# A change to a kernel

A Trainium2 kernel in raw Bass. Each change is traced through the code before it is run; then its result is given, and at the end why.

## The inputs

The reference program's inputs, by name, type and shape:

~~~text
L0_attn_x: float32 [16, 256, 128]
L0_attn_mask: int32 [4, 256]
L0_attn_Wq: float32 [128, 128]
L0_attn_bq: float32 [128]
L0_attn_Wk: float32 [128, 128]
L0_attn_bk: float32 [128]
L0_attn_Wv: float32 [128, 128]
L0_attn_bv: float32 [128]
L0_attn_Wo: float32 [128, 128]
L0_attn_bo: float32 [128]
L0_ffn_w_router: float32 [16, 128]
L0_ffn_gate_up_proj: float32 [16, 128, 512]
L0_ffn_down_proj: float32 [16, 256, 128]
L0_ffn_w_gate: float32 [256, 128]
L0_ffn_w_up: float32 [256, 128]
L0_ffn_w_down: float32 [128, 256]
~~~

## The kernel

This version passes the check below. Parts that the changes do not touch are left out, as marked.

~~~python
from contextlib import ExitStack
import concourse.bass as bass
from concourse import mybir
F32 = mybir.dt.float32
BF16 = mybir.dt.bfloat16
I32 = mybir.dt.int32
U32 = mybir.dt.uint32
ALU = mybir.AluOpType
ACT = mybir.ActivationFunctionType
AX = mybir.AxisListType.X
P = 128
EPS = 1e-5
EPS_DEN = 1e-6
RSQRT_MAGIC = float(0x5F3759DF)
def live(index, count):
    return not isinstance(index, int) or 0 <= index < count
def at_least(eng, sem, count):
    if not isinstance(count, int) or count > 0:
        eng.wait_ge(sem, count)
def run_steps(eng, body, first, lo, hi, last, unroll):
    assert (hi - lo) % unroll == 0
    for s in range(first, lo):
        body(s, s % unroll)
    with eng.Fori(0, (hi - lo) // unroll) as i:
        for u in range(lo, lo + unroll):
            body(i * unroll + u, u % unroll)
    for s in range(hi, last):
        body(s, s % unroll)
def run_quads(eng, body, first, lo, hi, last):
    assert (hi - lo) % 2 == 0
    for q in range(first, lo):
        for k in range(4):
            body(q, k)
    with eng.Fori(0, (hi - lo) // 2) as i:
        for q in range(lo, lo + 2):
            for k in range(4):
                body(i * 2 + q, k)
    for q in range(hi, last):
        for k in range(4):
            body(q, k)
def tiles(first, count=1):
    return bass.ds(first, count) if not isinstance(first, int) else slice(first, first + count)
def flat(ap):
    return ap.rearrange("p a b -> p (a b)")
class Series:
    def __init__(self, eng, sem, base):
        self.eng, self.sem, self.count = eng, sem, base
    def done(self, ins):
        ins.then_inc(self.sem, 1)
        self.count = self.count + 1
    def wait(self):
        at_least(self.eng, self.sem, self.count)
def rstd_steps(nc, series, st, width, scratch, rs, nm):
    mean_even, sq_even, mean_odd, sq_odd = st[1], st[2], st[4], st[5]
    ve, y, t, mean2 = scratch
    tensor, scalar, fused = nc.vector.tensor_tensor, nc.vector.tensor_scalar, nc.vector.scalar_tensor_tensor
    series.wait()
    yield series.done(tensor(t, mean_even, mean_odd, ALU.subtract))
    yield series.done(tensor(ve, sq_even, sq_odd, ALU.add))
    yield series.done(tensor(mean2, mean_even, mean_odd, ALU.add))
    series.wait()
    yield series.done(scalar(ve, ve, 1.0 / width, EPS, ALU.mult, ALU.add))
    yield series.done(fused(out=t, in0=t, scalar=0.25, in1=t, op0=ALU.mult, op1=ALU.mult))
    series.wait()
    yield series.done(tensor(ve, ve, t, ALU.add))
    series.wait()
    yield series.done(scalar(t.bitcast(I32), ve.bitcast(I32), 1, None, ALU.logical_shift_right))
    series.wait()
    yield series.done(scalar(y.bitcast(I32), t.bitcast(I32), -1.0, RSQRT_MAGIC, ALU.mult, ALU.add))
    for k in range(3):
        series.wait()
        yield series.done(tensor(t, y, y, ALU.mult))
        series.wait()
        yield series.done(fused(out=t, in0=t, scalar=-0.5, in1=ve, op0=ALU.mult, op1=ALU.mult))
        series.wait()
        yield series.done(fused(out=rs if k == 2 else y, in0=t, scalar=1.5, in1=y, op0=ALU.add, op1=ALU.mult))
    series.wait()
    yield fused(out=nm, in0=mean2, scalar=-0.5, in1=rs, op0=ALU.mult, op1=ALU.mult)
RSTD_STEPS = 17
ALLOC_STEPS = 18
def finish(steps):
    for ins in steps:
        pass
    return ins
def build(nc, x, wq, wk, wv, wo, bq, bk, bv, bo, w_router_t, gate_up, down, w_gate_t, w_up_t, w_down_t, out):
    B, S, D = x.shape
    NH = 16
    HD = D // NH
    E = w_router_t.shape[1]
    F = w_gate_t.shape[1]
    FC = F // P
    NTOK = B * S
    NT = NTOK // P
    TPB = S // P
    ST = (NTOK + E * (P - 1)) // P
    GT = 4
    NG = NT // GT
    QUADS = -(-ST // 4)
    GD = GT * D
    KVW = NH * HD * HD
    assert D == P and TPB == 2 and NT % GT == 0
    RW = 2 * D + 4
    SCALE, SHIFT, TOKEN = 2 * D, 2 * D + 1, 2 * D + 2
    x_dram = x.rearrange("b s d -> (b s) d").rearrange("(t p) d -> p t d", p=P)
    out_rows = out.rearrange("b s d -> (b s) d")
    sorted_rows = nc.dram_tensor("sorted_rows", (ST * P, RW), F32, kind="Internal").ap()
    sorted_tiles = sorted_rows.rearrange("(j p) d -> p j d", p=P)
    cleared_rows = sorted_rows.rearrange("(p j) d -> p j d", p=P)
    with ExitStack() as ctx:
        def sb(name, shape, dt=F32):
            return ctx.enter_context(nc.sbuf_tensor(name, shape, dt))
        def sem(name):
            return ctx.enter_context(nc.semaphore(name))
        col_index = sb("col_index", [P, P])
        row_index = sb("row_index", [P, 1])
        row_start = sb("row_start", [P, 1])
        ident = sb("ident", [P, P])
        upto = sb("upto", [P, P])
        ones = sb("ones", [P, P])
        before_bf = sb("before_bf", [P, P], BF16)
        ones_bf = sb("ones_bf", [P, P], BF16)
        from_last = sb("from_last", [P, E])
        wait_taker = sb("wait_taker", [P, 1])
        w_qkv = sb("w_qkv", [P, 3 * D])
        w_o = sb("w_o", [P, D])
        w_r = sb("w_r", [P, E])
        w_g = sb("w_g", [P, F])
        w_u = sb("w_u", [P, F])
        w_d = sb("w_d", [P, FC, D])
        w_exp = sb("w_exp", [P, E, 2 * F])
        w_exp_down = sb("w_exp_down", [P, E, FC, D])
        bias = sb("bias", [P, 4 * D])
# ... lines 133 to 136 left out
        stats = sb("stats", [P, NT, 6])
        rs1 = sb("rs1", [P, NT])
        nm1 = sb("nm1", [P, NT])
        scratch1 = sb("scratch1", [P, 4, NT])
        xn = sb("xn", [P, 2, D])
        xnT = sb("xnT", [P, 2, D])
        ex = sb("ex", [P, 2, 2 * D])
        rl = sb("rl", [P, 2, 2 * D])
        qk = sb("qk", [P, 4, 2 * D])
        vv = sb("vv", [P, 2, D])
        kv = sb("kv", [P, 4, KVW])
        zq = sb("zq", [P, D])
        den = sb("den", [P, NH])
        rden = sb("rden", [P, NH])
        prod = sb("prod", [P, KVW])
        num = sb("num", [P, D])
        att = sb("att", [P, 2, D])
        attT = sb("attT", [P, D])
        rstd2 = sb("rstd2", [P, 2, GT * (NG + 1)])
# ... lines 156 to 200 left out
        bank = [ctx.enter_context(nc.psum_tensor(f"bank{i}", [P, 512], F32)) for i in range(8)]
        CHUNKS = [(0, 4), (4, 12), (12, NT)]
# ... lines 203 to 207 left out
        s_iota = sem("indices_written")
# ... lines 209 to 213 left out
        s_xn = sem("xn_ready")
        s_xn_t = sem("xn_transposed")
        s_xnT = sem("xnT_ready")
        s_qkv = sem("qkv_projected")
        s_elu = sem("elu_halves_ready")
        s_v = sem("v_ready")
        s_qk = sem("qk_ready")
        s_kv = sem("kv_ready")
        s_z = sem("z_summed")
        s_s = sem("state_summed")
        s_chain = sem("attention_steps")
        s_att = sem("att_ready")
        s_att_t = sem("att_transposed")
        s_attT = sem("attT_ready")
        s_y = sem("y_projected")
        s_y_out = sem("y_stored")
        s_series2 = sem("norm_steps2")
        s_norm2 = sem("norms2_ready")
        s_x1 = sem("residual_added")
# ... lines 233 to 263 left out
        s_he = sem("expert_h_ready")
        s_de = sem("expert_down")
        s_sum = sem("ffn_summed")
        s_stats3 = sem("ffn_stats_ready")
        s_series3 = sem("norm_steps3")
        s_yn = sem("ffn_normed")
        s_fin = sem("output_ready")
        s_fin_last = sem("last_outputs_ready")
        s_out = sem("output_stored")
        CH = 6
        SN = RSTD_STEPS + 1
        SQ = RSTD_STEPS + 1
        ADDED_BY_POOL = 4 * (QUADS - 2)
        ps_qkv = [bank[0], bank[1]]
        ps_s = [(bank[2], bank[3]), (bank[4], bank[5])]
        ps_xT, ps_o = bank[6], bank[7]
        ps_t2, ps_r, ps_y2, ps_rank = bank[6], bank[0], bank[1], bank[7]
        ps_g, ps_u = [bank[2], bank[3]], [bank[4], bank[5]]
        ps_gue, ps_ye, ps_xs = [bank[2], bank[3]], [bank[0], bank[1]], bank[6]
# ... lines 283 to 285 left out
        def _(sp):
            for c, (t0, t1) in enumerate(CHUNKS):
                sp.dma_start(rows[:, t0:t1, 0:D], x_dram[:, t0:t1, :]).then_inc(s_x[c], 16)
                if c == 0:
                    for n, w in enumerate((wq, wk, wv)):
                        sp.dma_start(w_qkv[:, n * D:(n + 1) * D], w).then_inc(s_w, 16)
                    sp.dma_start(w_o[:], wo).then_inc(s_w, 16)
            sp.dma_start(w_r[:], w_router_t).then_inc(s_w2, 16)
            sp.dma_start(w_g[:], w_gate_t).then_inc(s_w2, 16)
            sp.dma_start(w_u[:], w_up_t).then_inc(s_w2, 16)
            sp.dma_start(w_d[:], w_down_t.rearrange("(c f) h -> f c h", f=P)).then_inc(s_w2, 16)
            sp.wait_ge(s_zero, 1)
            for j in range(0, ST, ST - NT):
                n = min(ST - NT, ST - j)
                sp.dma_start(cleared_rows[:, j:j + n, :], rows[:, NT:NT + n, :]).then_inc(s_cleared, 16)
            for e in range(0, E, 4):
                sp.dma_start(w_exp[:, e:e + 4, :],
                             gate_up[e:e + 4].rearrange("e h f -> h e f")).then_inc(s_wexp, 16)
                for c in range(FC):
                    sp.dma_start(w_exp_down[:, e:e + 4, c, :],
                                 down[e:e + 4, c * P:(c + 1) * P].rearrange("e f h -> f e h")).then_inc(s_wexp, 16)
            sp.wait_ge(s_scattered, 16 * NT)
            quads = [(q, min(q + 4, ST)) for q in range(0, ST, 4)]
            for n, (j0, j1) in enumerate(quads):
                if n >= 4:
                    sp.wait_ge(s_quad[n % 4], 16 * (n // 4))
                    sp.sem_inc(s_loaded, 1)
                sp.dma_start(rows[:, j0:j1, :], sorted_tiles[:, j0:j1, :]).then_inc(s_quad[n % 4], 16)
            for n in range(len(quads), len(quads) + 4):
                sp.wait_ge(s_quad[n % 4], 16 * (n // 4))
                sp.sem_inc(s_loaded, 1)
        @block.gpsimd
        def _(pool):
            for n, b in enumerate((bq, bk, bv, bo)):
                pool.dma_start(bias[:, n * D:(n + 1) * D],
                               b.rearrange("(o d) -> o d", o=1).to_broadcast([P, D])).then_inc(s_bias, 16)
            whole = dict(allow_small_or_imprecise_dtypes=True)
            nc.gpsimd.iota(col_index[:], [[1, P]], 0, 0, **whole).then_inc(s_iota, 1)
            nc.gpsimd.iota(row_index[:], [[0, 1]], 0, 1, **whole).then_inc(s_iota, 1)
            nc.gpsimd.iota(row_start[:], [[0, 1]], 0, P, **whole).then_inc(s_iota, 1)
            nc.gpsimd.memset(rows[:, NT:ST, :], 0.0).then_inc(s_zero, 1)
            nc.gpsimd.iota(rows[:, 0:NT, TOKEN], [[-P, NT]], NTOK, -1, **whole)
            nc.gpsimd.memset(rows[:, 0:NT, TOKEN + 1], 0.0)
            def step1(t, u):
                pool.wait_ge(s_qk, t + 1)
                pool.wait_ge(s_v, t + 1)
                at_least(pool, s_s, t - 2)
                k = qk[:, u, D:2 * D].rearrange("p (h o d) -> p h o d", h=NH, o=1).to_broadcast([P, NH, HD, HD])
                v = vv[:, u % 2, :].rearrange("p (h m o) -> p h m o", h=NH, o=1).to_broadcast([P, NH, HD, HD])
                nc.gpsimd.tensor_tensor(kv[:, u, :].rearrange("p (h m d) -> p h m d", h=NH, m=HD),
                                        k, v, ALU.mult).then_inc(s_kv, 1)
            run_steps(pool, step1, 0, 4, NT, NT, 4)
            for g in range(NG):
                u = g % 2
                own = slice(GT * g, GT * (g + 1))
                pool.wait_ge(s_tanh, g + 1)
                nc.gpsimd.tensor_scalar(score[:, u, :], half_tanh[:], 0.5, 0.5,
                                        ALU.mult, ALU.add).then_inc(s_score, 1)
                pool.wait_ge(s_score, g + 1)
                pos = slice(GT * (g + 1), GT * (g + 2))
                nc.gpsimd.tensor_tensor(rows[:, own, SCALE], rstd2[:, 0, pos], score[:, u, :],
                                        ALU.mult).then_inc(s_scale, 1)
                nc.gpsimd.tensor_tensor(rows[:, own, SHIFT], nmean2[:, 0, pos], score[:, u, :],
                                        ALU.mult).then_inc(s_scale, 1)
                pool.wait_ge(s_scale, 2 * g + 2)
                pool.wait_ge(s_sh_out, g + 1)
                pool.wait_ge(s_slot, g + 1)
                if g == 0:
                    pool.wait_ge(s_cleared, 16 * len(range(0, ST, ST - NT)))
                for t in range(GT * g, GT * (g + 1)):
                    nc.gpsimd.indirect_dma_start(
                        out=sorted_rows, out_offset=bass.IndirectOffsetOnAxis(ap=slot_i[:, t:t + 1], axis=0),
                        in_=rows[:, t, :], in_offset=None).then_inc(s_scattered, 16)
            for j in range(ST + 1):
                if j < ADDED_BY_POOL:
                    r = flat(rows[:, j:j + 1, 0:D])
                    pool.wait_ge(s_yn, j + 1)
                    nc.gpsimd.tensor_tensor(r, r, yn[:, j % 4, :], ALU.add).then_inc(s_fin, 1)
                if j > 0:
                    if j <= ADDED_BY_POOL:
                        pool.wait_ge(s_fin, j)
                    else:
                        pool.wait_ge(s_fin_last, j - ADDED_BY_POOL)
                    nc.gpsimd.indirect_dma_start(
                        out=out_rows, out_offset=bass.IndirectOffsetOnAxis(ap=token_i[:, j - 1:j], axis=0),
                        in_=rows[:, j - 1, 0:D], in_offset=None,
                        bounds_check=NTOK - 1, oob_is_err=False).then_inc(s_out, 16)
            pool.wait_ge(s_out, 16 * ST)
        @block.scalar
        def _(act):
            def step1(t, u):
                if live(t + 4, NT):
                    at = t + 4
                    act.wait_ge(s_norm1, len(CHUNKS) if not isinstance(t, int) else
                                1 + max(c for c, (t0, _) in enumerate(CHUNKS) if t0 <= at))
                    at_least(act, s_xn_t, t + 3)
                    nc.scalar.activation(xn[:, u % 2, :], flat(rows[:, tiles(at), 0:D]), ACT.Identity,
                                         bias=nm1[:, tiles(at)], scale=rs1[:, tiles(at)]).then_inc(s_xn, 1)
                if live(t + 3, NT):
                    act.wait_ge(s_xn_t, t + 4)
                    at_least(act, s_qkv, t + 2)
                    nc.scalar.copy(xnT[:, (u + 3) % 2, :], ps_xT[:, 0:D]).then_inc(s_xnT, 1)
                if live(t - 1, NT):
                    act.wait_ge(s_att_t, t)
                    at_least(act, s_y, t - 1)
                    nc.scalar.copy(attT[:], ps_o[:, 0:D]).then_inc(s_attT, 1)
                if live(t + 2, NT):
                    act.wait_ge(s_qkv, t + 3)
                    at_least(act, s_qk, t + 1)
                    nc.scalar.activation(ex[:, u % 2, :], ps_qkv[u % 2][:, 0:2 * D], ACT.Exp).then_inc(s_elu, 1)
                    nc.scalar.activation(rl[:, u % 2, :], ps_qkv[u % 2][:, 0:2 * D], ACT.Relu).then_inc(s_elu, 1)
                    at_least(act, s_kv, t + 1)
                    nc.scalar.copy(vv[:, u % 2, :], ps_qkv[u % 2][:, 2 * D:3 * D]).then_inc(s_v, 1)
                if live(t - 1, NT):
                    act.wait_ge(s_y, t)
                    nc.scalar.copy(flat(rows[:, tiles(t - 1), D:2 * D]), ps_o[:, D:2 * D]).then_inc(s_y_out, 1)
            def step2(s, u):
                if live(s, NG):
                    for f in range(FC):
                        act.wait_ge(s_gu, 2 * s + 1 + f)
                        at_least(act, s_h, 2 * s - 1 + f)
                        nc.scalar.activation(silu_g[:, f, :], ps_g[f][:], ACT.Silu).then_inc(s_silu, 1)
                if live(s + 1, NG):
                    act.wait_ge(s_xm_t, s + 2)
                    at_least(act, s_logit, s)
                    nc.scalar.copy(xmT[:, (u + 1) % 2, :], ps_t2[:]).then_inc(s_xmT, 1)
                if live(s + 3, NG):
                    act.wait_ge(s_norm2, s + 4)
                    for k in range(GT):
                        c = tiles(GT * (s + 3) + k)
                        ins = nc.scalar.activation(
                            ya[:, (u + 1) % 2, k * D:(k + 1) * D], flat(rows[:, c, D:2 * D]),
                            ACT.Identity, bias=nmean2[:, 1, c], scale=rstd2[:, 1, c])
                    ins.then_inc(s_ya, 1)
                if live(s + 2, NG):
                    act.wait_ge(s_norm2, s + 4)
                    at_least(act, s_xm_t, s + 1)
                    for k in range(GT):
                        c = tiles(GT * (s + 3) + k)
                        ins = nc.scalar.activation(
                            xm[:, u % 2, k * D:(k + 1) * D], flat(rows[:, tiles(GT * (s + 2) + k), 0:D]),
                            ACT.Identity, bias=nmean2[:, 0, c], scale=rstd2[:, 0, c])
                    ins.then_inc(s_xm, 1)
                if live(s, NG):
                    act.wait_ge(s_top, s + 1)
                    at_least(act, s_score, s)
                    nc.scalar.activation(half_tanh[:], top[:, u, :], ACT.Tanh, scale=0.5).then_inc(s_tanh, 1)
                    act.wait_ge(s_sh, s + 1)
                    nc.scalar.copy(rows[:, tiles(GT * s, GT), D:2 * D],
                                   ps_y2[:].rearrange("p (t d) -> p t d", d=D)).then_inc(s_sh_out, 1)
# ... lines 436 to 443 left out
            def step3(q, u):
# ... lines 445 to 454 left out
                if live(j + 3, ST):
                    act.wait_ge(s_xs_t, j + 4)
                    at_least(act, s_gue, j + 2)
                    nc.scalar.copy(xsT[:, (u + 1) % 2, :], ps_xs[:, 0:D]).then_inc(s_xsT, 1)
                if live(j + 2, ST):
                    act.wait_ge(s_gue, j + 3)
                    at_least(act, s_he, j + 1)
                    nc.scalar.activation(silu_e[:, u % 2, :], ps_gue[u % 2][:, 0:F], ACT.Silu).then_inc(s_silue, 1)
                if live(j + 4, ST):
                    nc.scalar.copy(w_now[:, u % 2, :], flat(w_exp[:, bass.ds(e, 1), :])).then_inc(s_wn, 1)
            run_quads(act, step3, -1, 1, 9, 12)
        @block.vector
        def _(dve):
            setup = Series(dve, s_setup, 0)
            dve.wait_ge(s_iota, 2)
            nc.vector.tensor_scalar(ident[:], col_index[:], row_index[:], None, ALU.is_equal).then_inc(s_const, 1)
            def norm_chunk(c):
                t0, t1 = CHUNKS[c]
                r = slice(t0, t1)
                dve.wait_ge(s_x[c], 16)
                for t in range(t0, t1):
                    ins = nc.vector.bn_stats(stats[:, t, :], rows[:, t, 0:D])
                setup.done(ins)
                return rstd_steps(nc, setup, [stats[:, r, n] for n in range(6)], D,
                                  [scratch1[:, n, r] for n in range(4)], rs1[:, r], nm1[:, r])
            first = norm_chunk(0)
            next(first), next(first), next(first)
            nc.vector.memset(ones[:], 1.0).then_inc(s_const, 1)
            next(first)
            nc.vector.memset(ones_bf[:], 1.0).then_inc(s_const, 1)
            next(first)
            setup.done(nc.vector.memset(bias_rows[:], 0.0))
            next(first), next(first)
            nc.vector.tensor_scalar(upto[:], col_index[:], row_index[:], None, ALU.is_ge).then_inc(s_const, 1)
            finish(first).then_inc(s_norm1, 1)
            nc.vector.tensor_scalar(before_bf[:], col_index[:], row_index[:], None, ALU.is_gt).then_inc(s_const, 1)
            nc.vector.tensor_scalar(from_last[:], col_index[:, 0:E], -1.0, float(E),
                                    ALU.mult, ALU.add).then_inc(s_const, 1)
            nc.vector.memset(taken[:, 1, :], 0.0)
            nc.vector.memset(room[:, 1, :], 0.0)
            nc.vector.memset(shift[:, 1, :], 0.0)
            nc.vector.memset(ends[:, 1, :], 0.0).then_inc(s_const, 1)
            dve.wait_ge(s_bias, 64)
            for n in range(3):
                src = bias if n == 0 else bias_left
                setup.done(nc.vector.tensor_copy(bias_part[:, n, :], src[:]))
                setup.wait()
                nc.vector.tensor_copy(bias_rows[32 * n:32 * n + 1, :],
                                      bias_part[32 * n:32 * n + 1, n, :]).then_inc(s_const, 1)
                if n < 2:
                    setup.done(nc.vector.tensor_tensor(bias_left[:], src[:], bias_part[:, n, :], ALU.subtract))
                    setup.wait()
            def step1(t, u):
                if live(t, NT):
                    dve.wait_ge(s_z, t + 1)
                    at_least(dve, s_chain, CH * t)
                    q = qk[:, u, 0:D]
                    nc.vector.tensor_tensor(zq[:], ps_qkv[u % 2][:, 3 * D:4 * D], q, ALU.mult).then_inc(s_chain, 1)
                if live(t + 1, NT):
                    dve.wait_ge(s_elu, 2 * (t + 2))
                    n = (u + 1) % 4
                    nc.vector.scalar_tensor_tensor(out=qk[:, n, :], in0=ex[:, n % 2, :], scalar=1.0,
                                                   in1=rl[:, n % 2, :], op0=ALU.min, op1=ALU.add).then_inc(s_qk, 1)
                if live(t, NT):
                    dve.wait_ge(s_chain, CH * t + 1)
                    nc.vector.tensor_reduce(den[:], zq[:].rearrange("p (h d) -> p h d", h=NH), AX,
                                            ALU.add).then_inc(s_chain, 1)
                    dve.wait_ge(s_s, t + 1)
                    for half in range(2):
                        w = KVW // 2
                        qb = qk[:, u, half * D // 2:(half + 1) * D // 2].rearrange(
                            "p (h o d) -> p h o d", h=NH // 2, o=1).to_broadcast([P, NH // 2, HD, HD])
                        ins = nc.vector.tensor_tensor(
                            prod[:, half * w:(half + 1) * w].rearrange("p (h m d) -> p h m d", h=NH // 2, m=HD),
                            ps_s[u % 2][half][:].rearrange("p (h m d) -> p h m d", h=NH // 2, m=HD), qb, ALU.mult)
                    ins.then_inc(s_chain, 1)
                    dve.wait_ge(s_chain, CH * t + 2)
                    nc.vector.tensor_scalar(rden[:], den[:], EPS_DEN, None, ALU.add).then_inc(s_chain, 1)
                    dve.wait_ge(s_chain, CH * t + 3)
                    nc.vector.tensor_reduce(num[:], prod[:].rearrange("p (n d) -> p n d", d=HD), AX,
                                            ALU.add).then_inc(s_chain, 1)
                    dve.wait_ge(s_chain, CH * t + 4)
                    nc.vector.reciprocal(rden[:], rden[:]).then_inc(s_chain, 1)
                    dve.wait_ge(s_chain, CH * t + 6)
                    at_least(dve, s_att_t, t - 1)
                    nc.vector.tensor_tensor(att[:, u % 2, :].rearrange("p (h m) -> p h m", h=NH),
                                            num[:].rearrange("p (h m) -> p h m", h=NH),
                                            rden[:].rearrange("p (h o) -> p h o", o=1).to_broadcast([P, NH, HD]),
                                            ALU.mult).then_inc(s_att, 1)
            def slot_steps(g, u):
                dve.wait_ge(s_rank, g + 1)
                last, now = 1 - u, u
                sr = Series(dve, s_alloc, ALLOC_STEPS * g)
                tensor, scalar, fused = nc.vector.tensor_tensor, nc.vector.tensor_scalar, nc.vector.scalar_tensor_tensor
                def wide(ap):
                    return ap.rearrange("p (o e) -> p o e", o=1).to_broadcast([P, GT, E])
# ... lines 551 to 554 left out
                yield sr.done(tensor(shift_taken[:], shift[:, last, :], taken[:, last, :], ALU.add))
                sr.wait()
                yield sr.done(fused(out=need[:], in0=taken[:, now, :], scalar=float(P - 1), in1=room[:, last, :],
                                    op0=ALU.add, op1=ALU.subtract))
                yield sr.done(tensor(in_new[:], ranks, wide(room_left[:]), ALU.is_ge))
                yield sr.done(tensor(slot_of[:], ranks, wide(shift_taken[:]), ALU.add))
                sr.wait()
                yield sr.done(scalar(need[:], need[:], 7, 7, ALU.logical_shift_right, ALU.logical_shift_left))
                sr.wait()
                yield sr.done(nc.vector.tensor_copy(grown[:], need[:]))
                sr.wait()
                yield sr.done(nc.vector.tensor_tensor_scan(given[:], ones[:, 0:E], grown[:], 0.0, ALU.mult, ALU.add))
                yield sr.done(tensor(room[:, now, :], room[:, last, :], grown[:], ALU.add))
                sr.wait()
                yield sr.done(scalar(ends[:, now, :], given[:], ends[:, last, E - 1:E], None, ALU.add))
                sr.wait()
                yield sr.done(tensor(shift_new[:], ends[:, now, :], room[:, now, :], ALU.subtract))
                yield nc.vector.tensor_copy(flat(all_ends[:, tiles(g), :]), ends[:, now, :])
                sr.wait()
                yield sr.done(tensor(shift_gain[:], shift_new[:], shift[:, last, :], ALU.subtract))
                sr.wait()
                yield sr.done(tensor(in_new[:], in_new[:], wide(shift_gain[:]), ALU.mult))
                yield sr.done(fused(out=moved[:], in0=grown[:], scalar=0.0, in1=shift_gain[:],
                                    op0=ALU.is_gt, op1=ALU.mult))
                sr.wait()
                yield sr.done(tensor(slot_of[:], slot_of[:], in_new[:], ALU.add))
                yield tensor(shift[:, now, :], shift[:, last, :], moved[:], ALU.add)
                sr.wait()
                yield sr.done(tensor(slot_of[:], slot_of[:], chosen[:, now, :, :], ALU.mult))
                sr.wait()
                yield sr.done(nc.vector.tensor_reduce(slot[:], slot_of[:], AX, ALU.add))
                sr.wait()
                yield nc.vector.tensor_copy(slot_i[:, tiles(GT * g, GT)], slot[:]).then_inc(s_slot, 1)
            def h_and_choice_steps(s, u):
                logits = ps_r[:, 0:GT * E].rearrange("p (k e) -> p k e", e=E)
                def h(f):
                    dve.wait_ge(s_silu, 2 * s + 1 + f)
                    at_least(dve, s_sh, s)
                    return nc.vector.tensor_tensor(hT[:, f, :], silu_g[:, f, :], ps_u[f][:], ALU.mult).then_inc(s_h, 1)
                yield h(0)
                dve.wait_ge(s_logit, s + 1)
# ... lines 596 to 602 left out
                yield nc.vector.tensor_tensor(
                    is_top[:], is_top[:], from_last[:].rearrange("p (o e) -> p o e", o=1).to_broadcast([P, GT, E]),
                    ALU.mult).then_inc(s_route, 1)
                dve.wait_ge(s_route, 3 * s + 2)
                yield nc.vector.tensor_reduce(first_top[:], is_top[:], AX, ALU.max).then_inc(s_route, 1)
# ... lines 608 to 612 left out
            def step2(s, u):
                alloc = slot_steps(s - 1, 1 - u) if live(s - 1, NG) else iter(())
                mains = h_and_choice_steps(s, u) if live(s, NG) else iter(())
                norm = Series(dve, s_series2, SN * (s + 3))
                if isinstance(s, int) and s < 0:
                    dve.wait_ge(s_y_out, NT if s == -1 else GT * (s + 4))
                for k in range(GT):
                    if live(s + 3, NG):
                        ins = nc.vector.bn_stats(stats2[:, 1, k, :], flat(rows[:, tiles(GT * (s + 3) + k), D:2 * D]))
                    if k > 1:
                        next(alloc, None)
                if live(s + 2, NG):
                    dve.wait_ge(s_ya, s + 3)
                    xg = rows[:, tiles(GT * (s + 2), GT), 0:D]
                    nc.vector.tensor_tensor(xg, xg, ya[:, u % 2, :].rearrange("p (t d) -> p t d", d=D),
                                            ALU.add).then_inc(s_x1, 1)
                    next(alloc, None)
                    dve.wait_ge(s_x1, s + 3)
                    nc.vector.memset(wait_taker[:], 0.0)
                    for k in range(GT):
                        ins = nc.vector.bn_stats(stats2[:, 0, k, :], flat(rows[:, tiles(GT * (s + 2) + k), 0:D]))
                        if k < GT - 1:
                            next(alloc, None), next(alloc, None)
                kinds = slice(0 if live(s + 2, NG) else 1, 2 if live(s + 3, NG) else 1)
                if kinds.start < kinds.stop:
                    norm.done(ins)
                    c = tiles(GT * (s + 3), GT)
                    norms = rstd_steps(nc, norm, [stats2[:, kinds, :, n] for n in range(6)], D,
                                       [scratch2[:, n, kinds, :] for n in range(4)],
                                       rstd2[:, kinds, c], nmean2[:, kinds, c])
                    for i, ins in enumerate(norms):
                        last = ins
                        next(alloc, None)
                        if i > 3 and i % 2 == 0:
                            next(mains, None)
                    last.then_inc(s_norm2, 1)
                for _ in alloc:
                    next(mains, None)
                for _ in mains:
                    pass
            step1(-1, 3)
            for c in range(1, len(CHUNKS)):
                finish(norm_chunk(c)).then_inc(s_norm1, 1)
                step1(c - 1, c - 1)
            run_steps(dve, step1, len(CHUNKS) - 1, 4, 28, NT - 2, 4)
            step2(-3, 1)
            step1(NT - 2, 2)
            step2(-2, 0)
            step1(NT - 1, 3)
            run_steps(dve, step2, -1, 1, 5, NG + 1, 2)
            dve.wait_ge(s_slot, NG)
            dve.wait_ge(s_iota, 3)
            setup.done(nc.vector.tensor_scalar(flat(passed[:]), flat(all_ends[:]), row_start[:], None, ALU.is_le))
            setup.wait()
            nc.vector.tensor_reduce(tile_rank[:], flat(passed[:]), AX, ALU.add).then_inc(s_tile_rank, 1)
            dve.wait_ge(s_tile_row, 1)
            setup.done(nc.vector.tensor_copy(tile_expert[:], ps_turn[0:1, 0:P]))
            setup.wait()
            nc.vector.tensor_scalar(tile_expert[:], tile_expert[:], E - 1, None, ALU.bitwise_and).then_inc(s_experts, 1)
            norms3 = {}
            def step3(q, u):
                j = 4 * q + u
                def norm_step(count=1):
                    for _ in range(count):
                        next(norms3["steps"], None)
# ... lines 678 to 684 left out
                if live(j - 8, ST):
# ... lines 686 to 688 left out
                    if live(j - 12, ST):
                        dve.wait_ge(s_fin, min(j - 11, ADDED_BY_POOL) if isinstance(j, int) else j - 11)
                    nc.vector.tensor_scalar(yn[:, u, :], flat(rows[:, i, D:2 * D]), rstd3[:, u:u + 1],
                                            nmean3[:, u:u + 1], ALU.mult, ALU.add).then_inc(s_yn, 1)
                if u:
                    norm_step()
                at_least(dve, s_sum, min(j, ST) if isinstance(j, int) else j)
                if live(j + 2, ST):
                    dve.wait_ge(s_silue, j + 3)
                    at_least(dve, s_de, j + 1)
                    nc.vector.tensor_tensor(hT_e[:, u % 2, :], silu_e[:, u % 2, :], ps_gue[u % 2][:, F:2 * F],
                                            ALU.mult).then_inc(s_he, 1)
                if u:
                    norm_step()
# ... lines 703 to 706 left out
                if live(j - 8, ST) and isinstance(j, int) and j - 8 >= ADDED_BY_POOL:
                    dve.wait_ge(s_yn, j - 7)
                    nc.vector.tensor_tensor(flat(rows[:, i, 0:D]), flat(rows[:, i, 0:D]), yn[:, u, :],
                                            ALU.add).then_inc(s_fin_last, 1)
                if live(j, ST):
                    r = flat(rows[:, tiles(j), D:2 * D])
                    dve.wait_ge(s_de, j + 1)
                    nc.vector.tensor_tensor(r, ps_ye[u % 2][:, 0:D], r, ALU.add).then_inc(s_sum, 1)
                norm_step(2 if u < 3 else 1)
                if u == 3:
                    norm_step(20)
            def norm_quad(q, n, norm):
                dve.wait_ge(s_stats3, min(4 * q, ST) if isinstance(q, int) else 4 * q)
                for ins in rstd_steps(nc, norm, [stats3[:, 0:n, k] for k in range(6)], D,
                                      [scratch3[:, k, 0:n] for k in range(4)], rstd3[:, 0:n], nmean3[:, 0:n]):
                    last = ins
                    yield ins
                norm.done(last)
                c = tiles(4 * (q - 1), n)
                yield nc.vector.tensor_scalar(token_i[:, c], rows[:, c, TOKEN], -1.0, float(NTOK),
                                              ALU.mult, ALU.add)
            run_quads(dve, step3, -1, 3, 11, QUADS + 2)
        @block.tensor
        def _(pe):
            def step1(t, u):
                odd = u % 2 == 1
                if live(t + 3, NT):
                    pe.wait_ge(s_xn, t + 4)
                    at_least(pe, s_xnT, t + 3)
                    nc.tensor.transpose(ps_xT[:, 0:D], xn[:, (u + 3) % 2, :], ident[:]).then_inc(s_xn_t, 1)
                if live(t, NT):
                    pe.wait_ge(s_qk, t + 1)
                    pe.wait_ge(s_v, t + 1)
                    z = ps_qkv[u % 2][:, 3 * D:4 * D]
                    if odd:
                        nc.tensor.matmul(z, ones[:], qk[:, u - 1, D:2 * D], start=True, stop=False)
                    nc.tensor.matmul(z, upto[:], qk[:, u, D:2 * D], start=not odd, stop=True).then_inc(s_z, 1)
                    pe.wait_ge(s_kv, t + 1)
                    at_least(pe, s_chain, CH * (t - 2) + 3)
                    for half in range(2):
                        cols = slice(half * 512, (half + 1) * 512)
                        if odd:
                            nc.tensor.matmul(ps_s[1][half][:], ones[:], kv[:, u - 1, cols], start=True, stop=False)
                        ins = nc.tensor.matmul(ps_s[u % 2][half][:], upto[:], kv[:, u, cols],
                                               start=not odd, stop=True)
                    ins.then_inc(s_s, 1)
                if live(t - 1, NT):
                    pe.wait_ge(s_att, t)
                    at_least(pe, s_y_out, t - 1)
                    nc.tensor.transpose(ps_o[:, 0:D], att[:, (u + 1) % 2, :], ident[:]).then_inc(s_att_t, 1)
                if live(t + 2, NT):
                    pe.wait_ge(s_xnT, t + 3)
                    if isinstance(t, int) and t == -2:
                        pe.wait_ge(s_const, 10)
                        pe.wait_ge(s_w, 64)
                    at_least(pe, s_chain, CH * t + 1)
                    nc.tensor.matmul(ps_qkv[u % 2][:, 0:3 * D], ones_bf[:], bias_rows[:, 0:3 * D],
                                     start=True, stop=False)
                    nc.tensor.matmul(ps_qkv[u % 2][:, 0:3 * D], xnT[:, u % 2, :], w_qkv[:],
                                     start=False, stop=True).then_inc(s_qkv, 1)
                if live(t - 1, NT):
                    pe.wait_ge(s_attT, t)
                    nc.tensor.matmul(ps_o[:, D:2 * D], ones_bf[:], bias_rows[:, 3 * D:4 * D],
                                     start=True, stop=False)
                    nc.tensor.matmul(ps_o[:, D:2 * D], attT[:], w_o[:], start=False, stop=True).then_inc(s_y, 1)
            pe.wait_ge(s_const, 1)
            run_steps(pe, step1, -3, 4, 28, NT + 1, 4)
            def step2(s, u):
                def gate_up_of(f):
                    if live(s, NG):
                        at_least(pe, s_h, 2 * s - 1 + f)
                        nc.tensor.matmul(ps_g[f][:], w_g[:, f * P:(f + 1) * P], xmT[:, u % 2, :],
                                         start=True, stop=True)
                        nc.tensor.matmul(ps_u[f][:], w_u[:, f * P:(f + 1) * P], xmT[:, u % 2, :],
                                         start=True, stop=True).then_inc(s_gu, 1)
                if live(s, NG):
                    pe.wait_ge(s_xmT, s + 1)
                gate_up_of(0)
                gate_up_of(1)
                if live(s + 1, NG):
                    pe.wait_ge(s_xm, s + 2)
                    at_least(pe, s_xmT, s + 1)
                    for k in range(GT):
                        ins = nc.tensor.transpose(ps_t2[:, k * P:(k + 1) * P],
                                                  xm[:, (u + 1) % 2, k * D:(k + 1) * D], ident[:])
                    ins.then_inc(s_xm_t, 1)
                if live(s, NG):
                    at_least(pe, s_chosen, s)
                    for k in range(GT):
                        ins = nc.tensor.matmul(ps_r[:, k * E:(k + 1) * E], xmT[:, u % 2, k * P:(k + 1) * P],
                                               w_r[:], start=True, stop=True)
                    ins.then_inc(s_logit, 1)
                    pe.wait_ge(s_h, 2 * s + 2)
                    at_least(pe, s_sh_out, s)
                    for k in range(GT):
                        for f in range(FC):
                            ins = nc.tensor.matmul(ps_y2[:, k * D:(k + 1) * D], hT[:, f, k * P:(k + 1) * P],
                                                   w_d[:, f, :], start=f == 0, stop=f == FC - 1)
                    ins.then_inc(s_sh, 1)
                if live(s, NG):
                    n = GT * E
                    pick = chosen[:, u, :, :].rearrange("p k e -> p (k e)")
                    pe.wait_ge(s_chosen, s + 1)
                    nc.tensor.matmul(ps_rank[:, 0:n], before_bf[:], pick, start=True, stop=False)
                    for k in range(1, GT):
                        nc.tensor.matmul(ps_rank[:, k * E:n], ones_bf[:], pick[:, 0:n - k * E],
                                         start=False, stop=k == GT - 1)
                    for k in range(GT):
                        ins = nc.tensor.matmul(ps_rank[:, n:n + E], ones_bf[:], pick[:, k * E:(k + 1) * E],
                                               start=k == 0, stop=k == GT - 1)
                    ins.then_inc(s_rank, 1)
            pe.wait_ge(s_w2, 64)
            pe.wait_ge(s_xnT, NT)
            step2(-1, 1)
            pe.wait_ge(s_chain, CH * NT)
            pe.wait_ge(s_y_out, NT)
            run_steps(pe, step2, 0, 1, 7, NG, 2)
            pe.wait_ge(s_tile_rank, 1)
            nc.tensor.matmul(ps_turn[0:1, 0:P], tile_rank[:], ident[:], start=True, stop=True).then_inc(s_tile_row, 1)
            def step3(q, u):
                j = 4 * q + u
                if live(j, ST):
                    e = pe.value_load(tile_expert[0:1, tiles(j)], min_val=0, max_val=E - 1)
                if live(j + 3, ST):
                    pe.wait_ge(s_xs, j + 4)
                    at_least(pe, s_xsT, j + 3)
                    nc.tensor.transpose(ps_xs[:, 0:D], xs[:, (u + 1) % 2, :], ident[:]).then_inc(s_xs_t, 1)
                if live(j + 2, ST):
                    pe.wait_ge(s_xsT, j + 3)
# ... lines 836 to 853 left out
_INS = ["x", "wq", "wk", "wv", "wo", "bq", "bk", "bv", "bo", "w_router_t", "gate_up", "down",
        "w_gate_t", "w_up_t", "w_down_t"]
def kernel(**inputs):
# ... lines 857 to 870 left out
    for name in _INS:
        a = np.ascontiguousarray(laid[name])
        arrays[f"in_{name}"] = a
        args.append(nc.dram_tensor(f"in_{name}", a.shape, mybir.dt.from_np(a.dtype), kind="ExternalInput").ap())
    out = nc.dram_tensor("out_0", laid["x"].shape, F32, kind="ExternalOutput").ap()
# ... lines 876 to 879 left out
~~~

## The check

Each version is built for the chip and then run in the instruction-level simulator with its race detector on. The run must end, and the outputs must be finite and agree with the reference within bounds. A version can fail by a data race, a semaphore race, a deadlock, NaN or inf, wrong values, a read of memory that it has not written, or a refusal by the build. The simulator fills memory that was never written with NaN and refuses most reads of bytes that still belong to an earlier tile.

## Change 1, to the kernel above

~~~diff
--- before.py
+++ after.py
@@ -98,6 +98,7 @@
     QUADS = -(-ST // 4)
     GD = GT * D
     KVW = NH * HD * HD
+    CW = D + NH
     assert D == P and TPB == 2 and NT % GT == 0
     RW = 2 * D + 4
     SCALE, SHIFT, TOKEN = 2 * D, 2 * D + 1, 2 * D + 2
@@ -120,6 +121,10 @@
         before_bf = sb("before_bf", [P, P], BF16)
         ones_bf = sb("ones_bf", [P, P], BF16)
         from_last = sb("from_last", [P, E])
+        row_index_less = sb("row_index_less", [P, 1])
+        head_start = sb("head_start", [P, CW])
+        in_head = sb("in_head", [P, CW])
+        head_mask = sb("head_mask", [P, CW])
         wait_taker = sb("wait_taker", [P, 1])
         w_qkv = sb("w_qkv", [P, 3 * D])
         w_o = sb("w_o", [P, D])
@@ -143,7 +148,10 @@
         ex = sb("ex", [P, 2, 2 * D])
         rl = sb("rl", [P, 2, 2 * D])
         qk = sb("qk", [P, 4, 2 * D])
-        vv = sb("vv", [P, 2, D])
+        vv = sb("vv", [P, 2, CW])
+        qT = sb("qT", [P, D])
+        carry = sb("carry", [P, CW])
+        carried = sb("carried", [P, CW])
         kv = sb("kv", [P, 4, KVW])
         zq = sb("zq", [P, D])
         den = sb("den", [P, NH])
@@ -220,6 +228,10 @@
         s_qk = sem("qk_ready")
         s_kv = sem("kv_ready")
         s_z = sem("z_summed")
+        s_q_t = sem("q_transposed")
+        s_qT = sem("qT_ready")
+        s_carried = sem("carry_multiplied")
+        s_c_out = sem("carried_stored")
         s_s = sem("state_summed")
         s_chain = sem("attention_steps")
         s_att = sem("att_ready")
@@ -270,7 +282,8 @@
         s_fin = sem("output_ready")
         s_fin_last = sem("last_outputs_ready")
         s_out = sem("output_stored")
-        CH = 6
+        CH = 7
+        Z_READ, S_READ = [3, 1], [4, 3]
         SN = RSTD_STEPS + 1
         SQ = RSTD_STEPS + 1
         ADDED_BY_POOL = 4 * (QUADS - 2)
@@ -322,6 +335,9 @@
             whole = dict(allow_small_or_imprecise_dtypes=True)
             nc.gpsimd.iota(col_index[:], [[1, P]], 0, 0, **whole).then_inc(s_iota, 1)
             nc.gpsimd.iota(row_index[:], [[0, 1]], 0, 1, **whole).then_inc(s_iota, 1)
+            nc.gpsimd.iota(row_index_less[:], [[0, 1]], 1 - HD, 1, **whole)
+            nc.gpsimd.iota(head_start[:, 0:D].rearrange("p (h d) -> p h d", h=NH), [[HD, NH], [0, HD]], 0, 0, **whole)
+            nc.gpsimd.iota(head_start[:, D:CW], [[HD, NH]], 0, 0, **whole).then_inc(s_iota, 1)
             nc.gpsimd.iota(row_start[:], [[0, 1]], 0, P, **whole).then_inc(s_iota, 1)
             nc.gpsimd.memset(rows[:, NT:ST, :], 0.0).then_inc(s_zero, 1)
             nc.gpsimd.iota(rows[:, 0:NT, TOKEN], [[-P, NT]], NTOK, -1, **whole)
@@ -331,7 +347,7 @@
                 pool.wait_ge(s_v, t + 1)
                 at_least(pool, s_s, t - 2)
                 k = qk[:, u, D:2 * D].rearrange("p (h o d) -> p h o d", h=NH, o=1).to_broadcast([P, NH, HD, HD])
-                v = vv[:, u % 2, :].rearrange("p (h m o) -> p h m o", h=NH, o=1).to_broadcast([P, NH, HD, HD])
+                v = vv[:, u % 2, 0:D].rearrange("p (h m o) -> p h m o", h=NH, o=1).to_broadcast([P, NH, HD, HD])
                 nc.gpsimd.tensor_tensor(kv[:, u, :].rearrange("p (h m d) -> p h m d", h=NH, m=HD),
                                         k, v, ALU.mult).then_inc(s_kv, 1)
             run_steps(pool, step1, 0, 4, NT, NT, 4)
@@ -384,7 +400,13 @@
                 if live(t + 3, NT):
                     act.wait_ge(s_xn_t, t + 4)
                     at_least(act, s_qkv, t + 2)
+                    if u % 2 and live(t, NT):
+                        act.wait_ge(s_q_t, t + 1)
                     nc.scalar.copy(xnT[:, (u + 3) % 2, :], ps_xT[:, 0:D]).then_inc(s_xnT, 1)
+                if u % 2 and live(t, NT):
+                    act.wait_ge(s_q_t, t + 1)
+                    at_least(act, s_carried, t - 1)
+                    nc.scalar.copy(qT[:], ps_xT[:, D:2 * D]).then_inc(s_qT, 2)
                 if live(t - 1, NT):
                     act.wait_ge(s_att_t, t)
                     at_least(act, s_y, t - 1)
@@ -395,10 +417,14 @@
                     nc.scalar.activation(ex[:, u % 2, :], ps_qkv[u % 2][:, 0:2 * D], ACT.Exp).then_inc(s_elu, 1)
                     nc.scalar.activation(rl[:, u % 2, :], ps_qkv[u % 2][:, 0:2 * D], ACT.Relu).then_inc(s_elu, 1)
                     at_least(act, s_kv, t + 1)
-                    nc.scalar.copy(vv[:, u % 2, :], ps_qkv[u % 2][:, 2 * D:3 * D]).then_inc(s_v, 1)
+                    nc.scalar.copy(vv[:, u % 2, 0:D], ps_qkv[u % 2][:, 2 * D:3 * D]).then_inc(s_v, 1)
                 if live(t - 1, NT):
                     act.wait_ge(s_y, t)
                     nc.scalar.copy(flat(rows[:, tiles(t - 1), D:2 * D]), ps_o[:, D:2 * D]).then_inc(s_y_out, 1)
+                if u % 2 and live(t, NT):
+                    act.wait_ge(s_carried, t + 1)
+                    at_least(act, s_att, t - 1)
+                    nc.scalar.copy(carried[:], ps_xT[:, 2 * D:2 * D + CW]).then_inc(s_c_out, 2)
             def step2(s, u):
                 if live(s, NG):
                     for f in range(FC):
@@ -490,6 +516,12 @@
             nc.vector.tensor_scalar(before_bf[:], col_index[:], row_index[:], None, ALU.is_gt).then_inc(s_const, 1)
             nc.vector.tensor_scalar(from_last[:], col_index[:, 0:E], -1.0, float(E),
                                     ALU.mult, ALU.add).then_inc(s_const, 1)
+            dve.wait_ge(s_iota, 3)
+            setup.done(nc.vector.tensor_scalar(in_head[:], head_start[:], row_index_less[:], None, ALU.is_ge))
+            setup.done(nc.vector.tensor_scalar(head_mask[:], head_start[:], row_index[:], None, ALU.is_le))
+            nc.vector.memset(vv[:, :, D:CW], 1.0)
+            setup.wait()
+            setup.done(nc.vector.tensor_tensor(head_mask[:], head_mask[:], in_head[:], ALU.mult))
             nc.vector.memset(taken[:, 1, :], 0.0)
             nc.vector.memset(room[:, 1, :], 0.0)
             nc.vector.memset(shift[:, 1, :], 0.0)
@@ -519,6 +551,8 @@
                     dve.wait_ge(s_chain, CH * t + 1)
                     nc.vector.tensor_reduce(den[:], zq[:].rearrange("p (h d) -> p h d", h=NH), AX,
                                             ALU.add).then_inc(s_chain, 1)
+                    if u % 2 == 0:
+                        nc.vector.tensor_tensor(carry[:], ps_qkv[0][:, 0:CW], head_mask[:], ALU.mult).then_inc(s_chain, 1)
                     dve.wait_ge(s_s, t + 1)
                     for half in range(2):
                         w = KVW // 2
@@ -528,14 +562,23 @@
                             prod[:, half * w:(half + 1) * w].rearrange("p (h m d) -> p h m d", h=NH // 2, m=HD),
                             ps_s[u % 2][half][:].rearrange("p (h m d) -> p h m d", h=NH // 2, m=HD), qb, ALU.mult)
                     ins.then_inc(s_chain, 1)
+                    multiplied = S_READ[u % 2]
                     dve.wait_ge(s_chain, CH * t + 2)
-                    nc.vector.tensor_scalar(rden[:], den[:], EPS_DEN, None, ALU.add).then_inc(s_chain, 1)
-                    dve.wait_ge(s_chain, CH * t + 3)
+                    if u % 2 == 0:
+                        nc.vector.tensor_scalar(rden[:], den[:], EPS_DEN, None, ALU.add).then_inc(s_chain, 1)
+                    else:
+                        dve.wait_ge(s_c_out, t + 1)
+                        nc.vector.scalar_tensor_tensor(out=rden[:], in0=den[:], scalar=EPS_DEN, in1=carried[:, D:CW],
+                                                       op0=ALU.add, op1=ALU.add).then_inc(s_chain, 1)
+                    dve.wait_ge(s_chain, CH * t + multiplied)
                     nc.vector.tensor_reduce(num[:], prod[:].rearrange("p (n d) -> p n d", d=HD), AX,
                                             ALU.add).then_inc(s_chain, 1)
-                    dve.wait_ge(s_chain, CH * t + 4)
+                    dve.wait_ge(s_chain, CH * t + multiplied + 1)
                     nc.vector.reciprocal(rden[:], rden[:]).then_inc(s_chain, 1)
-                    dve.wait_ge(s_chain, CH * t + 6)
+                    if u % 2:
+                        dve.wait_ge(s_chain, CH * t + multiplied + 2)
+                        nc.vector.tensor_tensor(num[:], num[:], carried[:, 0:D], ALU.add).then_inc(s_chain, 1)
+                    dve.wait_ge(s_chain, CH * (t + 1))
                     at_least(dve, s_att_t, t - 1)
                     nc.vector.tensor_tensor(att[:, u % 2, :].rearrange("p (h m) -> p h m", h=NH),
                                             num[:].rearrange("p (h m) -> p h m", h=NH),
@@ -661,7 +704,7 @@
             step1(NT - 1, 3)
             run_steps(dve, step2, -1, 1, 5, NG + 1, 2)
             dve.wait_ge(s_slot, NG)
-            dve.wait_ge(s_iota, 3)
+            dve.wait_ge(s_iota, 4)
             setup.done(nc.vector.tensor_scalar(flat(passed[:]), flat(all_ends[:]), row_start[:], None, ALU.is_le))
             setup.wait()
             nc.vector.tensor_reduce(tile_rank[:], flat(passed[:]), AX, ALU.add).then_inc(s_tile_rank, 1)
@@ -729,27 +772,30 @@
         @block.tensor
         def _(pe):
             def step1(t, u):
-                odd = u % 2 == 1
+                odd = u % 2
+                if live(t, NT):
+                    pe.wait_ge(s_qk, t + 1)
+                    pe.wait_ge(s_v, t + 1)
+                    ins = nc.tensor.matmul(ps_qkv[u % 2][:, 3 * D:4 * D], upto[:], qk[:, u, D:2 * D],
+                                           start=True, stop=True)
+                    if not odd:
+                        ins = nc.tensor.matmul(ps_qkv[0][:, 0:CW], qk[:, u, D:2 * D], vv[:, 0, :],
+                                               start=True, stop=True)
+                    ins.then_inc(s_z, 1)
+                    pe.wait_ge(s_kv, t + 1)
+                    at_least(pe, s_chain, CH * (t - 2) + S_READ[odd])
+                    for half in range(2):
+                        ins = nc.tensor.matmul(ps_s[u % 2][half][:], upto[:], kv[:, u, half * 512:(half + 1) * 512],
+                                               start=True, stop=True)
+                    ins.then_inc(s_s, 1)
+                if not odd and live(t - 1, NT):
+                    pe.wait_ge(s_c_out, t)
                 if live(t + 3, NT):
                     pe.wait_ge(s_xn, t + 4)
                     at_least(pe, s_xnT, t + 3)
                     nc.tensor.transpose(ps_xT[:, 0:D], xn[:, (u + 3) % 2, :], ident[:]).then_inc(s_xn_t, 1)
-                if live(t, NT):
-                    pe.wait_ge(s_qk, t + 1)
-                    pe.wait_ge(s_v, t + 1)
-                    z = ps_qkv[u % 2][:, 3 * D:4 * D]
-                    if odd:
-                        nc.tensor.matmul(z, ones[:], qk[:, u - 1, D:2 * D], start=True, stop=False)
-                    nc.tensor.matmul(z, upto[:], qk[:, u, D:2 * D], start=not odd, stop=True).then_inc(s_z, 1)
-                    pe.wait_ge(s_kv, t + 1)
-                    at_least(pe, s_chain, CH * (t - 2) + 3)
-                    for half in range(2):
-                        cols = slice(half * 512, (half + 1) * 512)
-                        if odd:
-                            nc.tensor.matmul(ps_s[1][half][:], ones[:], kv[:, u - 1, cols], start=True, stop=False)
-                        ins = nc.tensor.matmul(ps_s[u % 2][half][:], upto[:], kv[:, u, cols],
-                                               start=not odd, stop=True)
-                    ins.then_inc(s_s, 1)
+                if odd and live(t, NT):
+                    nc.tensor.transpose(ps_xT[:, D:2 * D], qk[:, u, 0:D], ident[:]).then_inc(s_q_t, 2)
                 if live(t - 1, NT):
                     pe.wait_ge(s_att, t)
                     at_least(pe, s_y_out, t - 1)
@@ -759,7 +805,7 @@
                     if isinstance(t, int) and t == -2:
                         pe.wait_ge(s_const, 10)
                         pe.wait_ge(s_w, 64)
-                    at_least(pe, s_chain, CH * t + 1)
+                    at_least(pe, s_chain, CH * t + Z_READ[odd])
                     nc.tensor.matmul(ps_qkv[u % 2][:, 0:3 * D], ones_bf[:], bias_rows[:, 0:3 * D],
                                      start=True, stop=False)
                     nc.tensor.matmul(ps_qkv[u % 2][:, 0:3 * D], xnT[:, u % 2, :], w_qkv[:],
@@ -769,6 +815,11 @@
                     nc.tensor.matmul(ps_o[:, D:2 * D], ones_bf[:], bias_rows[:, 3 * D:4 * D],
                                      start=True, stop=False)
                     nc.tensor.matmul(ps_o[:, D:2 * D], attT[:], w_o[:], start=False, stop=True).then_inc(s_y, 1)
+                if odd and live(t, NT):
+                    pe.wait_ge(s_qT, t + 1)
+                    pe.wait_ge(s_chain, CH * (t - 1) + Z_READ[0])
+                    nc.tensor.matmul(ps_xT[:, 2 * D:2 * D + CW], qT[:], carry[:], start=True, stop=True
+                                     ).then_inc(s_carried, 2)
             pe.wait_ge(s_const, 1)
             run_steps(pe, step1, -3, 4, 28, NT + 1, 4)
             def step2(s, u):
@@ -817,6 +868,7 @@
                     ins.then_inc(s_rank, 1)
             pe.wait_ge(s_w2, 64)
             pe.wait_ge(s_xnT, NT)
+            pe.wait_ge(s_c_out, NT)
             step2(-1, 1)
             pe.wait_ge(s_chain, CH * NT)
             pe.wait_ge(s_y_out, NT)
~~~

### Trace

1. Diff, in order.
- `CW = D + NH` = 144.
- New SBUF: `row_index_less` [P,1]; `head_start`, `in_head`, `head_mask`, `carry`, `carried` [P,144]; `qT` [P,128]; `vv` widened to [P,2,144].
- Semaphores `s_q_t`, `s_qT`, `s_carried`, `s_c_out`. `CH` 6→7, `Z_READ=[3,1]`, `S_READ=[4,3]`.
- Pool: three iotas, `s_iota` gains one; kv reads `vv[...,0:D]`.
- ACT: `qT` copy from `ps_xT[:,D:2D]`, `carried` copy from `ps_xT[:,256:400]`, an extra wait before the xnT copy.
- DVE: masks, ones in `vv[:,:,D:CW]`, `carry` on even tiles, additions on odd tiles, `s_iota` wait 4.
- PE: z and state matmuls moved before the xn transpose, odd accumulation removed, k·v matmul into bank 0, q transpose and carry matmul in bank 6, a wait before step2.

2. Masks. Pool order is col_index (1), row_index (2), row_index_less, head_start halves (3), row_start (4). DVE's `wait_ge(s_iota, 3)` covers both head_start parts and row_index_less, since each Q7 core takes instructions in turn and completion needs all eight cores. Base is 1-8=-7. `in_head`: 8h ≥ p-7; the other: 8h ≤ p. The product is p in [8h, 8h+7], with `setup.wait()` between. The row_start wait moved from 3 to 4, matching.

3. Ones in `vv`. Who orders this memset before PE's read? It precedes the `ends` memset that increments `s_const`. The counts are ident, ones, ones_bf, upto, before_bf, from_last, ends, and three bias rows: ten. PE waits `s_const` 10 at t=-2, before any qkv. ACT's first write to `vv` waits `s_qkv` 1, so it too follows the memset.

4. Chain counts. Even tile: zq 1, den 2, carry 3, prod 4, rden 5, num 6, reciprocal 7. Odd: zq 1, den 2, prod 3, rden 4, num 5, reciprocal 6, num add 7. Waits on even: +2 den, +4 prod, +5 rden, +7. On odd: +2, +3 prod, +4 rden, +5 num, +7. `Z_READ[0]=3` is carry, the last bank-0 reader; `Z_READ[1]=1` is zq; `S_READ` is 4 and 3, the prod counts. The final value is 224, equal to PE's `CH * NT`.

5. Does the k·v matmul overwrite bank 0 columns 0:144 while q, k or v of that tile are still unread? Tile 0: PE waits `s_qk` 1 (DVE formed it after `s_elu` 2, both activations) and `s_v` 1. All three ACT reads are over. `start=True` clears bits of the bank, yet the z group beside it has already stopped and its data stays. `s_z` rises only on the second matmul, so DVE reads neither early. The next write, tile 2's qkv, waits chain 3. At t=4 it waits 31, carry of tile 4.

6. Is the odd result equal to the old one? TPB is 2, so only the even tile precedes. `carry[d,h*8+m]` is the sum over tokens of k·v, masked to head h; column 128+h is the sum of k. `qT` as stationary gives q·carry per token. It is added to `den` before the reciprocal and to `num` before the division. Even tiles formerly used only `upto` as well. The algebra holds. DVE's carry has one PSUM input and one SBUF input, which the Trainium skill allows.

7. Bank 6, odd t=1. PE: xn transpose of tile 4 (`s_xnT` ≥ 4), then q transpose, `s_q_t`=2. ACT waits `s_q_t` 2 before xnT, so it does not read between the two. ACT then copies `qT`, `s_qT`=2. PE waits that before the carry matmul; FIFO on ACT puts the xnT read earlier. ACT waits `s_carried` 2 and copies, `s_c_out`=2. At t=2 PE waits `s_c_out` 2 before the next transpose. Columns end at 400, within 512.

8. Tail of bank 6: at t=29 no xn transpose runs, so its `s_xnT` wait is gone. Can the q transpose meet ACT's copy of tile 31? That copy is in ACT step 28, ahead of its attT copy. PE step 28 already waited `s_attT` 28 for y of tile 27, so the copy is done. At t=31 the last reader is carried of 29, covered at t=30 by `s_c_out` 30. Then `pe.wait_ge(s_c_out, NT)` guards `ps_t2`.

9. Reuse of the new buffers. `qT`: ACT at t=3 waits `s_carried` 2. `carry`: DVE at t=2 follows its own wait for `s_c_out` 2 in t=1, after PE's read. `carried`: ACT at t=3 waits `s_att` 2, which follows both DVE reads of tile 1. `vv[:,0]`: ACT's tile 2 write waits `s_qkv` 3, behind PE's k·v read in PE order. `qk` slot: tile 5 is formed in DVE step 4 after `s_z` 5, issued after PE step 1. Increments of 2 on odd tiles give t+1, as every wait expects; the skill's summary says compute semaphores step by 1, which leaves some doubt about the builder, though nothing printed forbids 2.

10. Cycle in the steady state, t=5? ACT's new early wait needs q transpose of 5: `s_qk` 6 (DVE step 4, from ACT step 3), `s_kv` 6, chain 24 (prod of tile 3), `s_xn` 9 issued just before. None waits on later ACT work. PE's carry matmul needs `s_qT` 6 and chain 31, tile 4. Before it PE needs `s_attT` 5, from `s_att` 5, DVE step 4. ACT's `s_qkv` 8 needs chain 36, zq of tile 5. DVE step 5 needs `s_c_out` 6 after issuing qk of tile 6. Closed without a cycle. PE's even step 6 waits `s_c_out` 6 after its z and state matmuls, and DVE can therefore proceed.

11. Junction with step2. DVE runs step2(-3), step1(30), step2(-2), step1(31). Step 31 now needs `s_c_out` 32 from ACT step 31, and step 29 needs 30 from ACT step 29. ACT's calls of step1 and step2 are left out. If its step2(-3) comes after ACT step1(29), and step2(-2) is not put ahead of what DVE needs, no wait cycles; that order cannot be confirmed.

12. Removed waits: the old z block's `s_qk`, `s_v`, `s_kv` and chain waits all reappear. PE's `u - 1` reads of `qk` and `kv` vanished, so pool's `s_s` ≥ t-2 stays more than enough. Space growth is about 3.5 KiB, small.

13. No fault emerges. The riskiest new access is the sharing of bank 6 by xn, q and the carry result; ACT's `act.wait_ge(s_q_t, t + 1)` and PE's `pe.wait_ge(s_c_out, t)` close it. Remaining doubt lies in the hidden ACT order. The forecast is a pass.

Verdict before the run: it passes the check (chance of passing: 83 in 100).

### Result

The version passed the check.

## Why change 1 passed

A near version failed with a data race:

~~~text
RaceCondition: Single-core race (core 0)
READ(den) without proper synchronization with prior op WRITE(den) which is DVE instruction #75, but this READ is only synchronized with DVE instructions through #73.
Prior Instruction I-2296 : DVE TensorReduce wait:S[attention_steps]>=1 out=[dt.float32@den_set:[[16, 128], [1, 16]]] in=[dt.float32@zq_set:[[128, 128], [8, 16], [1, 8]]] op=AluOpType.add axis=AxisListType.X  update:S[attention_steps]++1
[cut]
~~~

From that version to this one:

~~~diff
--- before.py
+++ after.py
@@ -564,4 +564,5 @@
                     ins.then_inc(s_chain, 1)
                     multiplied = S_READ[u % 2]
+                    dve.wait_ge(s_chain, CH * t + 2)
                     if u % 2 == 0:
                         nc.vector.tensor_scalar(rden[:], den[:], EPS_DEN, None, ALU.add).then_inc(s_chain, 1)
~~~

The weakest spot is the read of `den` into `rden` on the vector queue. On tile 0 the tensor_reduce into `den` brings `s_chain` to 2. The line `dve.wait_ge(s_chain, CH * t + 2)` then stands before both branches that read `den`.

The near version lacks exactly that line. Its message names the TensorReduce writing `den`, instruction #75, which waits for attention_steps 1 and so belongs to tile 0. The unsynchronized read is likely the even-branch `tensor_scalar(rden[:], den[:], ...)`, since the message is cut. "Only through #73" fits the last chain wait, 1, which covers `zq`; the `qk` operation lies between.

Nothing else orders the pair. `dve.wait_ge(s_s, t + 1)` leads to PE matmuls whose own chain wait is for tile t-2, the waits ahead of them in the PE queue reach at most the chain of tile t-1, and `dve.wait_ge(s_chain, CH * t + multiplied)` comes after the read.

The rule is the Trainium skill's: a same-engine read after write on VectorE needs a semaphore. It also reports that one intervening VectorE operation removed the stale read. The carry and two product operations intervene here, so harm on a chip from the near version is doubtful and not run.

The trace in hindsight. The forecast was right. Step 4 decided it: it lists "+2 den" among the waits for even and odd tiles, the line the near version lacks, though it does not single this out as the risk. Step 10 has one false detail: "`s_xn` 9 issued just before". ACT step 5 normalises tile 9, the tenth increment; the ninth, for tile 8, comes from ACT step 4. The conclusion stands, as the increment is earlier than stated. The pass settles, for this build and simulator, the doubt in step 9 about increments of 2, and step 11's doubt about the left-out ACT order, on which that step rested. Other recounts hold, 224 and 31 among them.

To carry over. When a change renumbers a semaphore chain and adds operations between a VectorE write and its VectorE read, check that a wait reaching the writer's own count still precedes the read in every branch.
